# A change to a kernel

A Trainium2 kernel in raw Bass. Each change is traced through the code before it is run; then its result is given, and at the end why.

## The inputs

The reference program's inputs, by name, type and shape:

~~~text
x: float32 [1, 2048, 256]
ctx_768: float32 [1, 1601, 192]
L0_attn_Wr: float32 [1024, 256]
L0_attn_br: float32 [1024]
L0_attn_Wk: float32 [1024, 256]
L0_attn_bk: float32 [1024]
L0_attn_Wv: float32 [1024, 256]
L0_attn_bv: float32 [1024]
L0_attn_Wo: float32 [256, 1024]
L0_attn_bo: float32 [256]
L0_attn_time_decay: float32 [1024]
L0_attn_U: float32 [1024]
L0_xattn_ln1_g: float32 [256]
L0_xattn_ln1_b: float32 [256]
L0_xattn_ln2_g: float32 [192]
L0_xattn_ln2_b: float32 [192]
L0_xattn_Wq: float32 [256, 256]
L0_xattn_bq: float32 [256]
L0_xattn_Wk: float32 [192, 256]
L0_xattn_bk: float32 [256]
L0_xattn_Wv: float32 [192, 256]
L0_xattn_bv: float32 [256]
L0_xattn_Wo: float32 [256, 256]
L0_xattn_bo: float32 [256]
L0_ffn_w1: float32 [1024, 256]
L0_ffn_conv_w: float32 [1024, 1, 3]
L0_ffn_conv_b: float32 [1024]
L0_ffn_w2: float32 [256, 1024]
~~~

## The kernel

This version passes the check below. Parts that the changes do not touch are left out, as marked.

~~~python
import math
from contextlib import ExitStack
import concourse.bass as bass
from concourse import mybir
F32 = mybir.dt.float32
F16 = mybir.dt.float16
ALU = mybir.AluOpType
ACT = mybir.ActivationFunctionType
AX_X = mybir.AxisListType.X
P = 128
T, C, HC = 2048, 256, 1024
TK, D2, E = 1601, 192, 256
CH = 512
NCH = T // CH
TPC = CH // P
NT = T // P
HT = T // 2
KC = C // P
CT = HC // P
NU = NCH * CT
KT = -(-TK // P)
KTAIL = TK - (KT - 1) * P
NX = NCH * KT
DB = D2 - P
KEY_CHUNKS = [(k, min(CH, TK - k)) for k in range(0, TK, CH)]
XS = 16.0
WS = 64.0
PS = XS * WS
RND = 1.5 * 2.0 ** 23
LN_EPS = 1e-5
QMAX = 127.0
_EPS = math.exp(-1 / 12)
EPS_RKV = (_EPS / 2.0, _EPS + 0.3 * 1 / 11, _EPS)
EXP_LO, EXP_HI = math.exp(-20.0), math.exp(10.0)
LN_SEED = 4
def bank_uses():
    last = len(KEY_CHUNKS) - 1
    def query(j):
        return ([[("zT", j, h)] for h in range(2)] + [[("qk", j, m)] for m in range(2)]
                + [[("peak", j, t, kc)] if kc < last - 1 else [("peak", j, t, kc), ("peak", j, t, last)]
                   for t in range(TPC) for kc in range(last)] + [[("shift", j, 0)]])
    first = query(0)
    plan = {(-2, 0): sum(first[:2], []), (-2, 1): sum(first[2:4], []), (-1, 0): sum(first[4:-1], []), (-1, 1): first[-1]}
    for j in range(NCH):
        if j + 1 < NCH:
            spots = [(k, h) for k in range(3, KT) for h in range(2)]
            uses = query(j + 1)
            for spot, use in zip(spots[:len(uses) - 1] + [(KT - 1, 0)], uses):
                plan.setdefault((j * KT + spot[0], spot[1]), []).extend(use)
        if j:
            for h in range(2):
                plan.setdefault((j * KT + 9 + h, 0), []).append(("xqT", j - 1, h))
    plan.setdefault((KT + 10, 0), []).append(("wmean", 0, 0))
    for c in range(CT):
        for h in range(2):
            plan.setdefault(((NCH - 1) * KT + 1 + c, h), []).append(("hidden", h, c))
    plan.setdefault(((NCH - 1) * KT + 11, 0), []).append(("edge", 0, 0))
    plan[(NX + 1, 0)] = [("xqT", NCH - 1, h) for h in range(2)]
    n, table, used = 0, {}, {bank: 0 for bank in range(2, 6)}
    for spot in sorted(plan):
        table[spot] = []
        for use in plan[spot]:
            bank = 2 + n % 4 if spot[0] < 0 else 4 + n % 2
            table[spot].append((bank, used[bank], *use))
            used[bank] += 1
            n += 1
    return table
USES = bank_uses()
WHERE = {use[2:]: use[:2] for uses in USES.values() for use in uses}
USED = {bank: 1 + max(use[1] for uses in USES.values() for use in uses if use[0] == bank) for bank in range(2, 6)}
SCORE_BANK = 6
def decoder_layer(nc, a, out):
    with ExitStack() as ctx:
        def sb(name, shape, dt=F32):
            return ctx.enter_context(nc.sbuf_tensor(name, shape, dt))
# ... lines 76 to 86 left out
        w1q = sb("w1q", [P, KC, HC], F16)
        w2q = sb("w2q", [P, CT, C], F16)
# ... lines 89 to 92 left out
        ffs = sb("ffs", [P, 12])
        edge = sb("edge", [P, 3, CT])
        qsc = sb("qsc", [P, 4, 16])
        REG = 38400
        reg = sb("reg", [P, REG])
        at = [0]
        def take(n, dt=F32):
            words = n if dt == F32 else n // 2
            v = reg[:, at[0]:at[0] + words]
            at[0] += words
            assert at[0] <= REG, at[0]
            return v if dt == F32 else v.bitcast(dt)
# ... lines 105 to 117 left out
        NS = 4
# ... lines 119 to 131 left out
        WQ, WQT, WOX, WKT, WVT, WK = (xw[:, i] for i in range(6))
# ... lines 133 to 164 left out
        w1raw = take(KC * HC)
        w2raw = take(CT * C)
        wrnd = take(KC * HC)
# ... lines 168 to 170 left out
        n16 = take(CT * T, F16).rearrange("p (c n) -> p c n", c=CT)
# ... lines 172 to 180 left out
        ps = ctx.enter_context(nc.psum_tensor("ps", [P, 8, CH], F32))
        def ps16(bank):
            return ps[:, bank, :].bitcast(F16)
        def flat(bank, n=4):
            return ps[:, bank:bank + n, :].rearrange("p b n -> p (b n)")
        BR, BK, BV, BU, NBR, BKU, BVP = (cols[:, CT * i:CT * (i + 1)] for i in range(7))
        G1, B1, G2, B2, BQ, BKX, BVX, KB, QB, QKB, G1S, G2S = (xcols[:, 2 * i:2 * i + 2] for i in range(12))
        CB = xcols[:, 24:25]
        class Sems(dict):
            def __missing__(self, name):
                self[name] = ctx.enter_context(nc.semaphore(name))
                return self[name]
        S = Sems()
        for name in ("d_wrkv d_xt0 d_xt1 d_cols d_xw d_rows d_ctx d_x d_td d_wo d_fc d_w1 d_out "
                     "idents ones ctx_zero ramp_made td_zero xt_zero x_plus_bo "
                     "w_hi w_ready dec_ready ramp_ready colprep "
                     "ctx_var ctx_seed kblk_ready kt_ps kt_ready "
                     "kq_ps kq_ready m2_ps wvo_copied vb_ps xw_scaled xw_hi xw_ready v_ps v_sum v_hi v_ready "
                     "xi_u xi_s xi_hi xi_ready "
                     "k_ps kw_ps v_mm r_ps eu_out e_out er_out eu_clip e_clip "
                     "euv_out ev_out cume_out cumev_out carry b_out a_out y_read d_done l_out r_out g_out ghi glo "
                     "wo_ps dve_step y_var y_seed x1_done "
                     "q_var q_seed z_out z_hi z_lo bank2_filled bank3_filled bank4_filled bank5_filled bank2_read bank3_read bank4_read bank5_read q_out q_hi q_lo shift_ready "
                     "s_ps p_out p_hi p_lo pv_ps pv_read p_const x2_var x2_seed x2_done "
                     "a_conv a_silu a_abs a_max b_mid b_conv b_silu b_abs b_max w_sum w_tern xq_out xq_hi xq_lo h_ps a_mid hm_ps hs_dv sb_ps "
                     "sb_out m_pool n_ready o_ps o_read o_var0 o_var1 o_seed0 o_seed1 o_scale o_ready").split():
            S[name]
        def used(eng, what, use):
            bank, n = WHERE[use]
            eng.wait_ge(S[f"bank{bank}_{what}"], n + 1)
        def hidden(c, j):
            return h2[:, j // 2, c, (j % 2) * CH:(j % 2 + 1) * CH]
        block = ctx.enter_context(nc.Block())
        @block.sync
        def _(eng):
            def load(dst, src, done):
                eng.dma_start(dst, src).then_inc(S[done], 16)
            def load_xt(j):
                lo, hi = (1 if j == 0 else 0), (CH + 1 if j == NCH - 1 else CH + 2)
                load(xtc[:, j % 2, :, lo:hi],
                     a["xT"].rearrange("(k p) n -> p k n", p=P)[:, :, j * CH - 1 + lo:j * CH - 1 + hi], f"d_xt{j % 2}")
# ... lines 222 to 243 left out
        def _(eng):
# ... lines 245 to 262 left out
            def interpolate_low(j, i):
                n = 3 * j + i
                eng.wait_ge(S["xi_hi"], n + 1)
                eng.tensor_tensor(xi[1][:, j % 2, i], xint[n % 2], xi[0][:, j % 2, i], ALU.subtract).then_inc(S["xi_ready"], 1)
            def z_low(j):
                eng.wait_ge(S["z_hi"], j + 1)
                eng.tensor_tensor(zh[:, 1], z1, zh[:, 0], ALU.subtract).then_inc(S["z_lo"], 1)
            for u in range(NU + 2):
                if u == CT * (NCH - 2):
# ... lines 272 to 284 left out
                if 0 <= v < NU:
                    eng.wait_ge(S["ghi"], v + 1)
                    if v >= 3:
                        eng.wait_ge(S["wo_ps"], v - 2)
                    eng.tensor_tensor(g16[1][:, v % 3], euv_a[:, v % NS], g16[0][:, v % 3], ALU.subtract).then_inc(S["glo"], 1)
                if u < NU:
                    eng.wait_ge(S["cumev_out"], u + 1)
                    eng.tensor_tensor(euv_a[:, s], cum_ev[:, c, 0:CH], euv_a[:, s], ALU.add).then_inc(S["a_out"], 1)
                if u < CT * (NCH - 1) and 3 <= u % CT < 6:
                    interpolate_low(u // CT + 1, u % CT - 3)
                if u == NU - 3:
                    z_low(0)
            for n in range(NX):
                j, k = divmod(n, KT)
                s = n % 3
                eng.wait_ge(S["p_hi"], n + 1)
                if n >= 3:
                    eng.wait_ge(S["pv_ps"], n - 2)
                eng.tensor_tensor(p16[1][:, s], p32[:, s], p16[0][:, s], ALU.subtract).then_inc(S["p_lo"], 1)
                if k == (2 if j == 0 else 1) and j + 1 < NCH:
                    z_low(j + 1)
                if k == 6 and j:
                    eng.wait_ge(S["xq_hi"], j)
                    eng.tensor_tensor(xqh[:, 1], xq32, xqh[:, 0], ALU.subtract).then_inc(S["xq_lo"], 1)
            for j in range(NCH):
                eng.wait_ge(S["sb_out"], j + 1)
                for c in range(CT - POOL_TILES, CT):
                    h = hidden(c, j)
                    eng.tensor_tensor(h, h, sbc[:, j * CH:(j + 1) * CH], ALU.mult).then_inc(S["m_pool"], 1)
        @block.scalar
        def _(eng):
            eng.preload_act_table_set("natural_log_exp_and_others")
            def load(dst, src, done):
                eng.dma_start(dst, src).then_inc(S[done], 16)
            eng.wait_ge(S["ctx_zero"], 1)
            load(ctx32[:, 0:KT - 1], a["ctx"][0:(KT - 1) * P].rearrange("(k p) n -> p k n", p=P), "d_ctx")
# ... lines 321 to 332 left out
            def seeds(which, n, var, done, count):
                eng.wait_ge(S[var], count + 1)
                eng.activation(lnw[:, which, 1, 0:n], lnw[:, which, 0, 0:n], ACT.Ln).then_inc(S[done], 1)
                eng.wait_ge(S[done], 2 * count + 1)
                eng.activation(lnw[:, which, 1, 0:n], lnw[:, which, 1, 0:n], ACT.Exp, scale=-0.5).then_inc(S[done], 1)
# ... lines 338 to 355 left out
            def interpolate(j, i):
                b, n = j % 2, 3 * j + i
                if i == 0:
                    eng.wait_ge(S[f"d_xt{b}"], 16 * (j // 2 + 1))
                if n:
                    eng.wait_ge(S["xi_s"], n)
                eng.activation(xtmp, xtc[:, b, :, 2:CH + 2], ACT.Copy, scale=XS * (1.0 - EPS_RKV[i])).then_inc(S["xi_u"], 1)
            def interpolate_high(j, i):
                b, n = j % 2, 3 * j + i
                eng.wait_ge(S["xi_s"], n + 1)
                if j >= 2:
                    eng.wait_ge(S["r_ps"], CT * (j - 1))
                eng.activation(xi[0][:, b, i], xint[n % 2], ACT.Copy).then_inc(S["xi_hi"], 1)
            for i in range(3):
                interpolate(0, i)
                interpolate_high(0, i)
            eng.wait_ge(S["colprep"], 3)
            eng.wait_ge(S["v_ready"], KT)
            def bank_step(spot):
                for bank, n, kind, j, i, *kc in USES.get(spot, ()):
                    b = j % 2
                    if kind in ("peak", "wmean", "edge"):
                        continue
                    if kind == "hidden":
                        eng.wait_ge(S["w_tern"], 1)
                    eng.wait_ge(S[f"bank{bank}_filled"], n + 1)
                    if kind == "zT":
                        eng.activation(zT[:, i], ps16(bank).rearrange("p (k n) -> p k n", k=KC), ACT.Copy).then_inc(S[f"bank{bank}_read"], 1)
                    elif kind == "qk":
                        if 2 * j + i >= 2:
                            eng.wait_ge(S["q_lo"], 2 * j + i - 1)
                        eng.activation(q64[:, i], ps[:, bank], ACT.Identity, bias=QKB[:, i:i + 1], scale=WS / PS).then_inc(S[f"bank{bank}_read"], 1)
                        eng.wait_ge(S[f"bank{bank}_read"], n + 1)
                        if j >= 2:
                            eng.wait_ge(S["s_ps"], KT * (j - 1))
                        eng.activation(qT[:, b, 2 * i], q64[:, i], ACT.Copy).then_inc(S["q_hi"], 1)
                    elif kind == "shift":
                        eng.activation(qT[DB:P, b, 3], ps16(bank)[DB:P, 0:CH], ACT.Copy).then_inc(S[f"bank{bank}_read"], 1)
                    elif kind == "xqT":
                        eng.activation(xqT[:, i, :, j * CH:(j + 1) * CH],
                                       ps16(bank).rearrange("p (k n) -> p k n", k=KC), ACT.Copy).then_inc(S[f"bank{bank}_read"], 1)
                    elif kind == "hidden":
                        eng.activation(hidden(i, j), ps[:, bank], ACT.Identity, bias=ffc[:, i, 3:4],
                                       scale=ffc[:, i, 1:2]).then_inc(S["a_mid"], 1)
            def z_high(j):
                eng.wait_ge(S["z_out"], TPC * (j + 1))
                if j:
                    for h in range(2):
                        used(eng, "filled", ("zT", j - 1, h))
                eng.activation(zh[:, 0], z1, ACT.Copy).then_inc(S["z_hi"], 1)
            def xq_high(j):
                eng.wait_ge(S["xq_out"], j + 1)
                if j:
                    for h in range(2):
                        used(eng, "filled", ("xqT", j - 1, h))
                eng.activation(xqh[:, 0], xq32, ACT.Copy).then_inc(S["xq_hi"], 1)
            for u in range(NU + 2):
                c = u % CT
# ... lines 414 to 485 left out
            def silu_a(c):
                if c == 0:
                    eng.wait_ge(S["a_conv"], 1)
                eng.activation(h2[:, 0, c], h2[:, 0, c], ACT.Silu).then_inc(S["a_silu"], 1)
                eng.wait_ge(S["a_silu"], c + 1)
                if c >= 2:
                    eng.wait_ge(S["a_max"], c)
                eng.activation(habs[:, 2 + c % 2], h2[:, 0, c], ACT.Abs).then_inc(S["a_abs"], 1)
            def middle_b(c):
                eng.wait_ge(S["h_ps"], c + 1)
                eng.activation(h2[:, 1, c], flat(2 * (c % 4), 2), ACT.Identity, bias=ffc[:, c, 3:4],
                               scale=ffc[:, c, 1:2]).then_inc(S["b_mid"], 1)
            def silu_b(c):
                eng.wait_ge(S["b_conv"], c + 1)
                eng.activation(h2[:, 1, c], h2[:, 1, c], ACT.Silu).then_inc(S["b_silu"], 1)
                eng.wait_ge(S["b_silu"], c + 1)
                if c == 2:
                    eng.wait_ge(S["a_max"], CT + 1)
                if c >= 4:
                    eng.wait_ge(S["b_max"], c - 2)
                eng.activation(habs[:, c % 4], h2[:, 1, c], ACT.Abs).then_inc(S["b_abs"], 1)
            def scales_out(j):
                eng.wait_ge(S["sb_ps"], j + 1)
                eng.activation(sbc[:, j * CH:(j + 1) * CH], ps[:, 4 + j], ACT.Copy).then_inc(S["sb_out"], 1)
            seeds(0, TPC, "x2_var", "x2_seed", NCH - 1)
            for c in range(2):
                silu_a(c)
            xq_high(NCH - 1)
            for c in range(2, 4):
                silu_a(c)
            bank_step((NX + 1, 0))
            for c in range(CT):
                middle_b(c)
                if c < 4:
                    silu_a(c + 4)
                else:
                    silu_b(c - 4)
            silu_b(4)
            silu_b(5)
            scales_out(0)
# ... lines 526 to 539 left out
        def _(eng):
            count = [0]
            def then(ins):
                count[0] += 1
                ins.then_inc(S["dve_step"], 1)
                eng.wait_ge(S["dve_step"], count[0])
            def ts(out, in0, s1, op0, s2=None, op1=None):
                if op1 is None:
                    return eng.tensor_scalar(out, in0, s1, None, op0)
                return eng.tensor_scalar(out, in0, s1, s2, op0, op1)
            def stt(out, in0, scalar, in1, op0, op1, **kw):
                return eng.scalar_tensor_tensor(out=out, in0=in0, scalar=scalar, in1=in1, op0=op0, op1=op1, **kw)
            def moments(which, tiles, var):
                n = len(tiles)
                for t, tile in enumerate(tiles):
                    last = eng.bn_stats(stats[:, which, t], tile)
                then(last)
                for t in range(n):
                    last = eng.bn_aggr(mv[:, which, t], stats[:, which, t])
                then(last)
                ts(lnw[:, which, 0, 0:n], mv[:, which, 0:n, 1], LN_EPS, ALU.add).then_inc(S[var], 1)
            def inv_sqrt(which, n, seed, count_, scale=1.0):
                w = lnw[:, which]
                eng.wait_ge(S[seed], 2 * count_ + 2)
                then(eng.tensor_tensor(w[:, 2, 0:n], w[:, 1, 0:n], w[:, 1, 0:n], ALU.mult))
                then(eng.tensor_tensor(w[:, 2, 0:n], w[:, 2, 0:n], w[:, 0, 0:n], ALU.mult))
                then(ts(w[:, 2, 0:n], w[:, 2, 0:n], -0.5 * scale, ALU.mult, 1.5 * scale, ALU.add))
                then(eng.tensor_tensor(w[:, 3, 0:n], w[:, 2, 0:n], w[:, 1, 0:n], ALU.mult))
            def normalise(out, in_, which, t):
                return ts(out, in_, mv[:, which, t, 0:1], ALU.subtract, lnw[:, which, 3, t:t + 1], ALU.mult)
# ... lines 570 to 607 left out
            eng.tensor_tensor(kblk[:, :, 1], ctx32[:, :, 0:P], kblk[:, :, 0], ALU.subtract)
            eng.tensor_tensor(kblk[:, :, 2, DB:P], ctx32[:, :, P:D2], kblk[:, :, 2, 0:DB], ALU.subtract).then_inc(S["kblk_ready"], 1)
            eng.wait_ge(S["m2_ps"], 1)
            for k in range(2):
# ... lines 612 to 624 left out
            eng.tensor_tensor(qkw[:, 1], m232, qkw[:, 0], ALU.subtract)
            eng.tensor_tensor(wvw[:, 1], v32, wvw[:, 0], ALU.subtract).then_inc(S["xw_ready"], 1)
            eng.wait_ge(S["vb_ps"], 1)
            then(eng.tensor_tensor(vbias, ps[:, 5, 0:C], row_box, ALU.add))
            then(ts(vbias, vbias, XS, ALU.mult))
            for i in range(3):
                eng.wait_ge(S["w_hi"], i + 1)
                stt(wrkv[1][:, i], w32[:, i], WS, wrkv[0][:, i], ALU.mult, ALU.subtract).then_inc(S["w_ready"], 1)
            eng.wait_ge(S["w_hi"], 4)
            stt(wo[1], wo32, WS, wo[0], ALU.mult, ALU.subtract).then_inc(S["w_ready"], 1)
            for k in range(KT):
                eng.wait_ge(S["v_ps"], k + 1)
# ... lines 637 to 639 left out
                if k:
                    eng.wait_ge(S["v_hi"], k)
                    eng.tensor_tensor(vals[:, 1, k - 1, 0:C], vrow[:, (k - 1) % 2], vals[:, 0, k - 1, 0:C],
                                      ALU.subtract).then_inc(S["v_ready"], 1)
            eng.wait_ge(S["v_hi"], KT)
            eng.tensor_tensor(vals[:, 1, KT - 1, 0:C], vrow[:, (KT - 1) % 2], vals[:, 0, KT - 1, 0:C],
                              ALU.subtract).then_inc(S["v_ready"], 1)
            eng.wait_ge(S["v_ready"], KT)
            def interpolate(j, i):
                b, n = j % 2, 3 * j + i
                eng.wait_ge(S["xi_u"], n + 1)
                if n >= 2:
                    eng.wait_ge(S["xi_ready"], n - 1)
                stt(xint[n % 2], xtc[:, b, :, 0:CH], XS * EPS_RKV[i], xtmp, ALU.mult, ALU.add).then_inc(S["xi_s"], 1)
            for c_ in (cum_e, cum_ev):
                eng.memset(c_[:, :, 0:1], 0.0).then_inc(S["carry"], 1)
            for i in range(3):
                interpolate(0, i)
                eng.wait_ge(S["xi_hi"], i + 1)
                eng.tensor_tensor(xi[1][:, 0, i], xint[i % 2], xi[0][:, 0, i], ALU.subtract).then_inc(S["xi_ready"], 1)
            def y_out(j):
                eng.wait_ge(S["wo_ps"], CT * (j + 1))
                eng.wait_ge(S["x_plus_bo"], TPC * (j + 1))
                for h in range(2):
                    tiles = xres[:, TPC * j + 2 * h:TPC * j + 2 * h + 2].rearrange("p t n -> p (t n)")
                    stt(tiles, ps[:, 6 + h], 1 / PS, tiles, ALU.mult, ALU.add).then_inc(S["y_read"], 1)
            def y_moments(j):
                eng.wait_ge(S["y_read"], 2 * (j + 1))
                if j:
                    eng.wait_ge(S["x1_done"], j)
                moments(0, [xres[:, TPC * j + t] for t in range(TPC)], "y_var")
            def x1_out(j):
                inv_sqrt(0, TPC, "y_seed", j)
                for t in range(TPC):
                    tile = xres[:, TPC * j + t]
                    last = normalise(tile, tile, 0, t)
                last.then_inc(S["x1_done"], 1)
            def z_moments(j):
                eng.wait_ge(S["x1_done"], j + 1)
                moments(1, [xres[:, TPC * j + t] for t in range(TPC)], "q_var")
            def z_rows(j):
                inv_sqrt(1, TPC, "q_seed", j, XS)
                if j:
                    eng.wait_ge(S["z_lo"], j)
                for t in range(TPC):
                    normalise(z1[:, t], xres[:, TPC * j + t], 1, t).then_inc(S["z_out"], 1)
                eng.wait_ge(S["z_out"], TPC * (j + 1))
                for t in range(TPC):
                    then(stt(cprod, z1[:, t], 1.0, cvec[:, :], ALU.mult, ALU.mult, accum_out=cm[:, 0, t:t + 1]))
            def bank_step(spot):
                for bank, n, kind, j, i, *kc in USES.get(spot, ()):
                    b = j % 2
                    if kind == "qk":
                        eng.wait_ge(S["q_hi"], 2 * j + i + 1)
                        h = P if i == 0 else DB
                        eng.tensor_tensor(qT[0:h, b, 2 * i + 1], q64[0:h, i], qT[0:h, b, 2 * i], ALU.subtract).then_inc(S["q_lo"], 1)
                    elif kind == "peak":
                        t, (kc,) = i, kc
                        eng.wait_ge(S[f"bank{bank}_filled"], n + 1)
                        eng.tensor_reduce(peak[:, t, kc:kc + 1], ps[:, bank, 0:KEY_CHUNKS[kc][1]], AX_X, ALU.max).then_inc(S[f"bank{bank}_read"], 1)
                        if (t, kc) == (TPC - 1, len(KEY_CHUNKS) - 1):
                            for kc_ in range(len(KEY_CHUNKS)):
                                used(eng, "read", ("peak", j, t, kc_))
                            then(eng.tensor_reduce(cm[:, 1], peak, AX_X, ALU.max))
                            then(ts(cm[:, 2], cm[:, 0], CB, ALU.add))
                            then(eng.tensor_tensor(cm[:, 3], cm[:, 1], cm[:, 2], ALU.add))
                            then(eng.tensor_tensor(cm[:, 4], cm[:, 2], cm[:, 3], ALU.subtract))
                            then(ts(cm[:, 5], cm[:, 4], 1 / XS, ALU.mult))
                            then(eng.tensor_copy(shift16[:, :, DB], cm[:, 5]))
                            eng.tensor_tensor(shift16[:, :, DB + 1], cm[:, 5], shift16[:, :, DB], ALU.subtract).then_inc(S["shift_ready"], 1)
                    elif kind == "wmean":
                        eng.wait_ge(S[f"bank{bank}_filled"], n + 1)
                        then(ts(ffs[:, 2:4], ps[:, bank, 0:2], 1.0 / (HC * C), ALU.mult, 1e-5, ALU.max))
                        eng.reciprocal(ffs[:, 4:6], ffs[:, 2:4]).then_inc(S[f"bank{bank}_read"], 1)
                    elif kind == "hidden":
                        y, h = hidden(i, j), ps[:, bank]
                        eng.wait_ge(S["a_mid"], 2 * i + j + 1)
                        stt(y[:, 1:CH], h[:, 0:CH - 1], ffc[:, i, 0:1], y[:, 1:CH], ALU.mult, ALU.add)
                        if j:
                            before = hidden(i, j - 1)[:, CH - 1:CH]
                            used(eng, "read", ("hidden", j - 1, i))
                            stt(y[:, 0:1], edge[:, j - 1, i:i + 1], ffc[:, i, 0:1], y[:, 0:1], ALU.mult, ALU.add)
                            stt(before, h[:, 0:1], ffc[:, i, 2:3], before, ALU.mult, ALU.add)
                        then(eng.tensor_copy(edge[:, j, i:i + 1], h[:, CH - 1:CH]))
                        stt(y[:, 0:CH - 1], h[:, 1:CH], ffc[:, i, 2:3], y[:, 0:CH - 1], ALU.mult, ALU.add).then_inc(S[f"bank{bank}_read"], 1)
                    elif kind == "edge":
                        eng.wait_ge(S[f"bank{bank}_filled"], n + 1)
                        eng.tensor_tensor(edge[:, 2], ps[:, bank, 0:CT], ffc[:, :, 2], ALU.mult).then_inc(S[f"bank{bank}_read"], 1)
                        used(eng, "read", ("edge", 0, 0))
                        used(eng, "read", ("hidden", 1, CT - 1))
                        eng.tensor_tensor(h2[:, 0, :, HT - 1], h2[:, 0, :, HT - 1], edge[:, 2], ALU.add).then_inc(S["a_conv"], 1)
            for u in range(NU + 2):
                j, c = divmod(u, CT)
# ... lines 733 to 737 left out
                if u < NU:
                    s, vb = u % NS, 3 * (u % 2) + 1
                    eng.wait_ge(S["eu_out"], u + 1)
                    ts(eu_b[:, s], eu_b[:, s], EXP_HI, ALU.min, EXP_LO, ALU.max).then_inc(S["eu_clip"], 1)
                    eng.wait_ge(S["v_mm"], u + 1)
                    if u >= NS:
# ... lines 744 to 772 left out
                if u < NU:
                    eng.wait_ge(S["e_out"], u + 1)
                    ts(e_sl[:, u % 2], e_sl[:, u % 2], EXP_HI, ALU.min, EXP_LO, ALU.max).then_inc(S["e_clip"], 1)
                    eng.wait_ge(S["e_clip"], u + 1)
                    if u >= 2:
# ... lines 778 to 791 left out
            def quantise_rows(j):
                rows = xres[:, TPC * j:TPC * (j + 1)]
                then(eng.tensor_reduce(qsc[:, 0, 0:TPC], rows, AX_X, ALU.max, apply_absolute_value=True))
                then(ts(qsc[:, 0, 0:TPC], qsc[:, 0, 0:TPC], 1e-5, ALU.max))
                eng.reciprocal(qsc[:, 1, 0:TPC], qsc[:, 0, 0:TPC])
                then(ts(qsc[:, 2, 0:TPC], qsc[:, 0, 0:TPC], XS / QMAX, ALU.mult))
                then(ts(qsc[:, 1, 0:TPC], qsc[:, 1, 0:TPC], QMAX, ALU.mult))
                if j:
                    eng.wait_ge(S["xq_lo"], j)
                for t in range(TPC):
                    last = ts(xq32[:, t], rows[:, t], qsc[:, 1, t:t + 1], ALU.mult, RND, ALU.add)
                then(last)
                then(ts(xq32, xq32, RND, ALU.subtract, QMAX, ALU.min))
                for t in range(TPC):
                    last = ts(xq32[:, t], xq32[:, t], qsc[:, 2, t:t + 1], ALU.mult)
                last.then_inc(S["xq_out"], 1)
            def weight_step(i):
                raw, dst, m = ((w1raw, w1q, 0), (w2raw, w2q, 1))[i // 3]
                if i % 3 == 0:
                    then(ts(wrnd, raw, ffs[:, 4 + m:5 + m], ALU.mult, RND, ALU.add))
                elif i % 3 == 1:
                    then(ts(wrnd, wrnd, RND, ALU.subtract, 1.0, ALU.min))
                else:
                    then(ts(dst[:, :, :].rearrange("p k n -> p (k n)"), wrnd, -1.0, ALU.max))
            bank_step((-1, 0))
            bank_step((-1, 1))
            y_out(NCH - 1)
            y_moments(NCH - 2)
            z_moments(1)
            x1_out(NCH - 2)
            def pv_out(j):
                eng.wait_ge(S["pv_ps"], KT * (j + 1))
                then(eng.reciprocal(rsum, ps[:, 0:TPC, C]))
                for t in range(TPC):
                    tile = xres[:, TPC * j + t]
                    last = stt(tile, ps[:, t, 0:C], rsum[:, t:t + 1], tile, ALU.mult, ALU.add)
                last.then_inc(S["pv_read"], 1)
                eng.wait_ge(S["pv_read"], j + 1)
                moments(0, [xres[:, TPC * j + t] for t in range(TPC)], "x2_var")
            def x2_out(j):
                inv_sqrt(0, TPC, "x2_seed", j)
                for t in range(TPC):
                    tile = xres[:, TPC * j + t]
                    last = normalise(tile, tile, 0, t)
                last.then_inc(S["x2_done"], 1)
                eng.wait_ge(S["x2_done"], j + 1)
            for n in range(NX + 2):
# ... lines 839 to 843 left out
                if n == 3:
                    x1_out(NCH - 1)
                if k == 1 and j:
                    pv_out(j - 1)
                if k == 3 and j:
                    x2_out(j - 1)
                if k == 4 and j:
                    quantise_rows(j - 1)
                bank_step((n, 0))
                if k == Z_EARLY and j + 2 < NCH:
                    z_moments(j + 2)
                if j == 1 and k == 8:
                    eng.wait_ge(S["d_w1"], 32)
                    eng.tensor_reduce(ffs[:, 0:1], w1raw, AX_X, ALU.add, apply_absolute_value=True)
                    eng.tensor_reduce(ffs[:, 1:2], w2raw, AX_X, ALU.add, apply_absolute_value=True).then_inc(S["w_sum"], 1)
                if j == 2 and 6 <= k < 12:
                    weight_step(k - 6)
                if j == 2 and k == 12:
                    eng.wait_ge(S["d_fc"], 16)
                    for c in range(CT):
                        last = ts(ffc[:, c, 0:3], ffc[:, c, 0:3], ffs[:, 2:3], ALU.mult, 1 / XS, ALU.mult)
                    last.then_inc(S["w_tern"], 1)
                    eng.wait_ge(S["w_tern"], 1)
                bank_step((n, 1))
            x2_out(NCH - 1)
            quantise_rows(NCH - 1)
            def conv_b(c):
                h, y = flat(2 * (c % 4), 2), h2[:, 1, c]
                eng.wait_ge(S["b_mid"], c + 1)
                stt(y[:, 1:HT], h[:, 0:HT - 1], ffc[:, c, 0:1], y[:, 1:HT], ALU.mult, ALU.add)
                then(stt(y[:, 0:1], edge[:, 1, c:c + 1], ffc[:, c, 0:1], y[:, 0:1], ALU.mult, ALU.add))
                stt(y[:, 0:HT - 1], h[:, 1:HT], ffc[:, c, 2:3], y[:, 0:HT - 1], ALU.mult, ALU.add).then_inc(S["b_conv"], 1)
            def max_a(c):
                eng.wait_ge(S["a_abs"], c + 1)
                eng.wait_ge(S["a_max"], c + 1)
                eng.tensor_tensor(hmax[:, 0:HT], habs[:, 2 + c % 2], hmax[:, 0:HT], ALU.max).then_inc(S["a_max"], 1)
            def max_b(c):
                eng.wait_ge(S["b_abs"], c + 1)
                eng.wait_ge(S["b_max"], c + 1)
                eng.tensor_tensor(hmax[:, HT:T], habs[:, c % 4], hmax[:, HT:T], ALU.max).then_inc(S["b_max"], 1)
            def token_scales(j):
                t4 = slice(TPC * j, TPC * (j + 1))
                eng.wait_ge(S["hm_ps"], j + 1)
                then(eng.tensor_reduce(qsc[:, 0, t4], ps[:, j].rearrange("p (t n) -> p t n", t=TPC), AX_X, ALU.max))
                then(ts(qsc[:, 0, t4], qsc[:, 0, t4], 1e-5, ALU.max))
                eng.reciprocal(qsc[:, 1, t4], qsc[:, 0, t4])
                then(ts(qsc[:, 2, t4], qsc[:, 0, t4], ffs[:, 3:4], ALU.mult, 1 / QMAX, ALU.mult))
                then(ts(qsc[:, 1, t4], qsc[:, 1, t4], QMAX, ALU.mult))
                if j >= 2:
                    eng.wait_ge(S["sb_ps"], j - 1)
                for t in range(TPC):
                    last = eng.tensor_copy(sfull[:, j % 2, t], qsc[:, 1, TPC * j + t:TPC * j + t + 1].to_broadcast([P, P]))
                last.then_inc(S["hs_dv"], 1)
            def round_hidden(j):
                cs, fs = slice(j * CH, (j + 1) * CH), slice((j % 2) * CH, (j % 2 + 1) * CH)
                m = CT - POOL_TILES
                eng.wait_ge(S["sb_out"], j + 1)
                for c in range(m):
                    last = eng.tensor_tensor(hidden(c, j), hidden(c, j), sbc[:, cs], ALU.mult)
                then(last)
                eng.tensor_scalar(n16[:, 0:m, cs], h2[:, j // 2, 0:m, fs], RND, RND, ALU.add, ALU.subtract)
                eng.wait_ge(S["m_pool"], POOL_TILES * (j + 1))
                eng.tensor_scalar(n16[:, m:CT, cs], h2[:, j // 2, m:CT, fs], RND, RND,
                                  ALU.add, ALU.subtract).then_inc(S["n_ready"], 1)
            def onto_residual(j):
                w = j % 2
                eng.wait_ge(S["o_ps"], j + 1)
                for t in range(TPC):
                    tile = xres[:, TPC * j + t]
                    src = ps[:, j + 4 * (t // 2), (t % 2) * C:(t % 2 + 1) * C]
                    last = stt(tile, src, qsc[:, 2, TPC * j + t:TPC * j + t + 1], tile, ALU.mult, ALU.add)
                then(last)
                if j >= 2:
                    eng.wait_ge(S["o_ready"], TPC * (j - 1))
                moments(w, [xres[:, TPC * j + t] for t in range(TPC)], f"o_var{w}")
            def last_scale(j):
                w = j % 2
                inv_sqrt(w, TPC, f"o_seed{w}", j // 2)
                stt(lnw[:, w, 2, 0:TPC], mv[:, w, 0:TPC, 0], -1.0, lnw[:, w, 3, 0:TPC], ALU.mult, ALU.mult).then_inc(S["o_scale"], 1)
            eng.memset(hmax[:, 0:HT], 0.0).then_inc(S["a_max"], 1)
            eng.memset(hmax[:, HT:T], 0.0).then_inc(S["b_max"], 1)
            max_a(0)
            eng.wait_ge(S["xq_hi"], NCH)
            eng.tensor_tensor(xqh[:, 1], xq32, xqh[:, 0], ALU.subtract).then_inc(S["xq_lo"], 1)
            max_a(1)
            max_a(2)
            for c in range(CT):
                conv_b(c)
                if c + 3 < CT:
                    max_a(c + 3)
            token_scales(0)
            token_scales(1)
            for c in range(6):
                max_b(c)
            round_hidden(0)
            for c in range(6, CT):
                max_b(c)
            token_scales(2)
            token_scales(3)
            round_hidden(1)
            onto_residual(0)
            round_hidden(2)
# ... lines 946 to 953 left out
        def _(eng):
            def mm(out_, lhsT, rhs, start, stop, loose=False):
                return eng.matmul(out_, lhsT, rhs, start=start, stop=stop, skip_group_check=loose)
            eng.wait_ge(S["d_rows"], 16 * 3)
# ... lines 958 to 982 left out
            mm(ps[:, 5, 0:C], bc[:, 2, 0], wvo32[:, 0], False, False)
            mm(ps[:, 5, 0:C], bc[0:DB, 2, 1], wvo32[0:DB, 1], False, True).then_inc(S["vb_ps"], 1)
            eng.wait_ge(S["idents"], 4)
            eng.wait_ge(S["kblk_ready"], 1)
# ... lines 987 to 993 left out
            for k in range(KT):
# ... lines 995 to 1002 left out
                mm(dst, parts[2], wvw[:, 0, 1], False, False)
                mm(dst, parts[2][0:DB], wvw[0:DB, 1, 1], False, True).then_inc(S["v_ps"], 1)
            def product(bank, i, u, done, need):
                j, c = divmod(u, CT)
# ... lines 1007 to 1017 left out
            def through_wo(u):
# ... lines 1019 to 1030 left out
                last.then_inc(S["wo_ps"], 1)
            def ffn_product(dst, c, tokens):
                m = 0
                for k in range(KC):
                    for h in range(2):
                        last = mm(dst, w1q[:, k, c * P:(c + 1) * P], xqT[:, h, k, tokens], m == 0, m == 3)
                        m += 1
                return last
            def bank_step(spot):
                for bank, n, kind, j, i, *kc in USES.get(spot, ()):
                    b = j % 2
                    if n:
                        eng.wait_ge(S[f"bank{bank}_read"], n)
                    if kind == "zT":
                        eng.wait_ge(S["z_lo"], j + 1)
                        for k in range(KC):
                            for t in range(TPC):
                                last = eng.transpose(ps16(bank)[:, k * CH + t * P:k * CH + (t + 1) * P],
                                                     zh[:, i, t, k * P:(k + 1) * P], ident16[:, :])
                    elif kind == "qk":
                        for h in range(2):
                            used(eng, "read", ("zT", j, h))
                        m = 0
                        for k in range(KC):
                            for hw, hx in ((0, 0), (0, 1), (1, 0)):
                                last = mm(ps[:, bank], qkw[:, hw, k, i * P:(i + 1) * P], zT[:, hx, k], m == 0, m == 5)
                                m += 1
                    elif kind == "peak":
                        t, (kc,) = i, kc
                        k0, w = KEY_CHUNKS[kc]
                        eng.wait_ge(S["q_hi"], 2 * j + 2)
                        q = slice(t * P, (t + 1) * P)
                        mm(ps[:, bank, 0:w], qT[:, b, 0, q], keysT[:, 0, k0:k0 + w], True, False)
                        last = mm(ps[:, bank, 0:w], qT[:, b, 2, q], keysT[:, 2, k0:k0 + w], False, True)
                    elif kind == "shift":
                        eng.wait_ge(S["shift_ready"], j + 1)
                        for t in range(TPC):
                            last = eng.transpose(ps16(bank)[:, t * P:(t + 1) * P], shift16[:, t], ident16[:, :])
                    elif kind == "xqT":
                        eng.wait_ge(S["xq_lo"], j + 1)
                        for k in range(KC):
                            for t in range(TPC):
                                last = eng.transpose(ps16(bank)[:, k * CH + t * P:k * CH + (t + 1) * P],
                                                     xqh[:, i, t, k * P:(k + 1) * P], ident16[:, :])
                    elif kind == "hidden":
                        eng.wait_ge(S["w_tern"], 1)
                        for h in range(2):
                            used(eng, "read", ("xqT", j, h))
                        last = ffn_product(ps[:, bank], i, slice(j * CH, (j + 1) * CH))
                    elif kind == "edge":
                        for h in range(2):
                            used(eng, "read", ("xqT", 2, h))
                        for c in range(CT):
                            last = ffn_product(ps[:, bank, c:c + 1], c, slice(HT, HT + 1))
                    elif kind == "wmean":
                        eng.wait_ge(S["w_sum"], 1)
                        last = mm(ps[:, bank, 0:2], ones32[:, :], ffs[:, 0:2], True, True)
                    last.then_inc(S[f"bank{bank}_filled"], 1)
            eng.wait_ge(S["dec_ready"], 1)
# ... lines 1090 to 1119 left out
            def scores(n):
                j, k = divmod(n, KT)
                b, w = j % 2, (KTAIL if k == KT - 1 else P)
                if k == 0:
                    eng.wait_ge(S["q_lo"], 2 * j + 2)
                    used(eng, "read", ("shift", j, 0))
                if n >= 2:
                    eng.wait_ge(S["p_out"], n - 1)
                for m, (kb, qb) in enumerate(((0, 0), (1, 0), (0, 1), (2, 2), (3, 3))):
                    last = mm(ps[0:w, SCORE_BANK + n % 2], keysT[:, kb, k * P:k * P + w], qT[:, b, qb], m == 0, m == 4)
                last.then_inc(S["s_ps"], 1)
            def weigh(n):
# ... lines 1132 to 1137 left out
                for t in range(TPC):
                    q = slice(t * P, (t + 1) * P)
                    for m, (hp, hv) in enumerate(((0, 0), (0, 1), (1, 0))):
                        last = mm(ps[:, t, 0:C + 1], p16[hp][0:w, s, q], vals[0:w, hv, k], k == 0 and m == 0,
                                  k == KT - 1 and m == 2)
                last.then_inc(S["pv_ps"], 1)
            eng.wait_ge(S["y_read"], 2 * NCH)
            for n in range(NX + 2):
                if n < NX:
                    scores(n)
                    bank_step((n, 0))
                if n >= 2:
                    weigh(n - 2)
                bank_step((n, 1))
            bank_step((NX + 1, 0))
            for bank, n in USED.items():
                eng.wait_ge(S[f"bank{bank}_read"], n)
            eng.wait_ge(S["w_tern"], 1)
            eng.wait_ge(S["p_out"], NX)
            for c in range(CT):
                if c >= 4:
                    eng.wait_ge(S["b_conv"], c - 3)
                for j in range(NCH // 2, NCH):
                    last = ffn_product(ps[:, 2 * (c % 4) + j % 2], c, slice(j * CH, (j + 1) * CH))
                last.then_inc(S["h_ps"], 1)
            def channel_max(j):
                for t in range(TPC):
                    last = eng.transpose(ps[:, j, t * P:(t + 1) * P], hmax[:, (TPC * j + t) * P:(TPC * j + t + 1) * P], ident32[:, :])
                last.then_inc(S["hm_ps"], 1)
            def spread_scales(j):
                eng.wait_ge(S["hs_dv"], j + 1)
                for t in range(TPC):
                    last = eng.transpose(ps[:, 4 + j, t * P:(t + 1) * P], sfull[:, j % 2, t], ident32[:, :])
                last.then_inc(S["sb_ps"], 1)
            eng.wait_ge(S["b_conv"], CT)
            for half, done in enumerate(("a_max", "b_max")):
                eng.wait_ge(S[done], CT + 1)
                for j in (2 * half, 2 * half + 1):
                    channel_max(j)
                for j in (2 * half, 2 * half + 1):
                    spread_scales(j)
            for j in range(NCH):
                eng.wait_ge(S["n_ready"], j + 1)
                for t in range(TPC):
                    dst = ps[:, j + 4 * (t // 2), (t % 2) * C:(t % 2 + 1) * C]
                    tok = slice(j * CH + t * P, j * CH + (t + 1) * P)
                    for c in range(CT):
                        last = mm(dst, n16[:, c, tok], w2q[:, c], c == 0, c == CT - 1)
                last.then_inc(S["o_ps"], 1)
POOL_TILES = 3
Z_EARLY = 11
LAG = 4
_OUT_SHAPE = (1, T, C)
def kernel(**inputs):
    import numpy as _np
    import concourse.bacc as _bacc
    from concourse import mybir as _mybir
    from concourse.bass_utils import run_bass_kernel_spmd as _run
    g = {n: _np.asarray(v) for n, v in inputs.items()}
    at, xa, ff = "L0_attn_", "L0_xattn_", "L0_ffn_"
    def columns(v):
        if v.shape[0] == D2:
            v = _np.concatenate([v, v[P:]])
        return v.reshape(-1, P).T
    def doubled(m):
        return _np.concatenate([m, m[..., P:]], axis=-1)
# ... lines 1204 to 1217 left out
    aps = {n: nc.dram_tensor(f"in_{n}", v.shape, _mybir.dt.from_np(v.dtype), kind="ExternalInput").ap()
           for n, v in arrays.items()}
    out = nc.dram_tensor("out_0", (T, C), _mybir.dt.float32, kind="ExternalOutput").ap()
# ... lines 1221 to 1224 left out
~~~

## The check

Each version is built for the chip and then run in the instruction-level simulator with its race detector on. The run must end, and the outputs must be finite and agree with the reference within bounds. A version can fail by a data race, a semaphore race, a deadlock, NaN or inf, wrong values, a read of memory that it has not written, or a refusal by the build. The simulator fills memory that was never written with NaN and refuses most reads of bytes that still belong to an earlier tile.

## Change 1, to the kernel above

~~~diff
--- before.py
+++ after.py
@@ -202,7 +202,7 @@
                      "wo_ps dve_step y_var y_seed x1_done "
                      "q_var q_seed z_out z_hi z_lo bank2_filled bank3_filled bank4_filled bank5_filled bank2_read bank3_read bank4_read bank5_read q_out q_hi q_lo shift_ready "
                      "s_ps p_out p_hi p_lo pv_ps pv_read p_const x2_var x2_seed x2_done "
-                     "a_conv a_silu a_abs a_max b_mid b_conv b_silu b_abs b_max w_sum w_tern xq_out xq_hi xq_lo h_ps a_mid hm_ps hs_dv sb_ps "
+                     "a_conv a_silu a_abs a_max b_mid b_conv b_silu b_abs b_max w_sum w_tern w_step taps xq_out xq_hi xq_lo h_ps a_mid hm_ps hs_dv sb_ps "
                      "sb_out m_pool n_ready o_ps o_read o_var0 o_var1 o_seed0 o_seed1 o_scale o_ready").split():
             S[name]
         def used(eng, what, use):
@@ -294,6 +294,16 @@
                     interpolate_low(u // CT + 1, u % CT - 3)
                 if u == NU - 3:
                     z_low(0)
+            def ternary(i):
+                raw, dst, m = ((w1raw, w1q, 0), (w2raw, w2q, 1))[i // 4]
+                q = slice((i % 4) * CH, (i % 4 + 1) * CH)
+                if i == 0:
+                    used(eng, "read", ("wmean", 0, 0))
+                eng.tensor_scalar(wrnd[:, q], raw[:, q], ffs[:, 4 + m:5 + m], RND, ALU.mult, ALU.add).then_inc(S["w_step"], 1)
+                eng.wait_ge(S["w_step"], 2 * i + 1)
+                eng.tensor_scalar(wrnd[:, q], wrnd[:, q], RND, 1.0, ALU.subtract, ALU.min).then_inc(S["w_step"], 1)
+                eng.wait_ge(S["w_step"], 2 * i + 2)
+                eng.tensor_scalar(dst[:, :, :].rearrange("p k n -> p (k n)")[:, q], wrnd[:, q], -1.0, None, ALU.max).then_inc(S["w_tern"], 1)
             for n in range(NX):
                 j, k = divmod(n, KT)
                 s = n % 3
@@ -303,12 +313,14 @@
                 eng.tensor_tensor(p16[1][:, s], p32[:, s], p16[0][:, s], ALU.subtract).then_inc(S["p_lo"], 1)
                 if k == (2 if j == 0 else 1) and j + 1 < NCH:
                     z_low(j + 1)
+                if j >= 2 and k in (3, 5, 8, 10):
+                    ternary(4 * (j - 2) + (3, 5, 8, 10).index(k))
                 if k == 6 and j:
                     eng.wait_ge(S["xq_hi"], j)
                     eng.tensor_tensor(xqh[:, 1], xq32, xqh[:, 0], ALU.subtract).then_inc(S["xq_lo"], 1)
             for j in range(NCH):
                 eng.wait_ge(S["sb_out"], j + 1)
-                for c in range(CT - POOL_TILES, CT):
+                for c in range(CT - POOL_TILES[j], CT):
                     h = hidden(c, j)
                     eng.tensor_tensor(h, h, sbc[:, j * CH:(j + 1) * CH], ALU.mult).then_inc(S["m_pool"], 1)
         @block.scalar
@@ -377,7 +389,7 @@
                     if kind in ("peak", "wmean", "edge"):
                         continue
                     if kind == "hidden":
-                        eng.wait_ge(S["w_tern"], 1)
+                        eng.wait_ge(S["taps"], 1)
                     eng.wait_ge(S[f"bank{bank}_filled"], n + 1)
                     if kind == "zT":
                         eng.activation(zT[:, i], ps16(bank).rearrange("p (k n) -> p k n", k=KC), ACT.Copy).then_inc(S[f"bank{bank}_read"], 1)
@@ -511,9 +523,9 @@
             for c in range(2):
                 silu_a(c)
             xq_high(NCH - 1)
+            bank_step((NX + 1, 0))
             for c in range(2, 4):
                 silu_a(c)
-            bank_step((NX + 1, 0))
             for c in range(CT):
                 middle_b(c)
                 if c < 4:
@@ -805,20 +817,6 @@
                 for t in range(TPC):
                     last = ts(xq32[:, t], xq32[:, t], qsc[:, 2, t:t + 1], ALU.mult)
                 last.then_inc(S["xq_out"], 1)
-            def weight_step(i):
-                raw, dst, m = ((w1raw, w1q, 0), (w2raw, w2q, 1))[i // 3]
-                if i % 3 == 0:
-                    then(ts(wrnd, raw, ffs[:, 4 + m:5 + m], ALU.mult, RND, ALU.add))
-                elif i % 3 == 1:
-                    then(ts(wrnd, wrnd, RND, ALU.subtract, 1.0, ALU.min))
-                else:
-                    then(ts(dst[:, :, :].rearrange("p k n -> p (k n)"), wrnd, -1.0, ALU.max))
-            bank_step((-1, 0))
-            bank_step((-1, 1))
-            y_out(NCH - 1)
-            y_moments(NCH - 2)
-            z_moments(1)
-            x1_out(NCH - 2)
             def pv_out(j):
                 eng.wait_ge(S["pv_ps"], KT * (j + 1))
                 then(eng.reciprocal(rsum, ps[:, 0:TPC, C]))
@@ -856,14 +854,12 @@
                     eng.wait_ge(S["d_w1"], 32)
                     eng.tensor_reduce(ffs[:, 0:1], w1raw, AX_X, ALU.add, apply_absolute_value=True)
                     eng.tensor_reduce(ffs[:, 1:2], w2raw, AX_X, ALU.add, apply_absolute_value=True).then_inc(S["w_sum"], 1)
-                if j == 2 and 6 <= k < 12:
-                    weight_step(k - 6)
-                if j == 2 and k == 12:
+                if j == 1 and k == 12:
                     eng.wait_ge(S["d_fc"], 16)
                     for c in range(CT):
                         last = ts(ffc[:, c, 0:3], ffc[:, c, 0:3], ffs[:, 2:3], ALU.mult, 1 / XS, ALU.mult)
-                    last.then_inc(S["w_tern"], 1)
-                    eng.wait_ge(S["w_tern"], 1)
+                    last.then_inc(S["taps"], 1)
+                    eng.wait_ge(S["taps"], 1)
                 bank_step((n, 1))
             x2_out(NCH - 1)
             quantise_rows(NCH - 1)
@@ -896,13 +892,13 @@
                 last.then_inc(S["hs_dv"], 1)
             def round_hidden(j):
                 cs, fs = slice(j * CH, (j + 1) * CH), slice((j % 2) * CH, (j % 2 + 1) * CH)
-                m = CT - POOL_TILES
+                m = CT - POOL_TILES[j]
                 eng.wait_ge(S["sb_out"], j + 1)
                 for c in range(m):
                     last = eng.tensor_tensor(hidden(c, j), hidden(c, j), sbc[:, cs], ALU.mult)
                 then(last)
                 eng.tensor_scalar(n16[:, 0:m, cs], h2[:, j // 2, 0:m, fs], RND, RND, ALU.add, ALU.subtract)
-                eng.wait_ge(S["m_pool"], POOL_TILES * (j + 1))
+                eng.wait_ge(S["m_pool"], sum(POOL_TILES[:j + 1]))
                 eng.tensor_scalar(n16[:, m:CT, cs], h2[:, j // 2, m:CT, fs], RND, RND,
                                   ALU.add, ALU.subtract).then_inc(S["n_ready"], 1)
             def onto_residual(j):
@@ -922,18 +918,20 @@
                 stt(lnw[:, w, 2, 0:TPC], mv[:, w, 0:TPC, 0], -1.0, lnw[:, w, 3, 0:TPC], ALU.mult, ALU.mult).then_inc(S["o_scale"], 1)
             eng.memset(hmax[:, 0:HT], 0.0).then_inc(S["a_max"], 1)
             eng.memset(hmax[:, HT:T], 0.0).then_inc(S["b_max"], 1)
-            max_a(0)
             eng.wait_ge(S["xq_hi"], NCH)
             eng.tensor_tensor(xqh[:, 1], xq32, xqh[:, 0], ALU.subtract).then_inc(S["xq_lo"], 1)
+            max_a(0)
             max_a(1)
             max_a(2)
             for c in range(CT):
                 conv_b(c)
                 if c + 3 < CT:
                     max_a(c + 3)
+            max_b(0)
             token_scales(0)
+            max_b(1)
             token_scales(1)
-            for c in range(6):
+            for c in range(2, 6):
                 max_b(c)
             round_hidden(0)
             for c in range(6, CT):
@@ -1073,7 +1071,7 @@
                                 last = eng.transpose(ps16(bank)[:, k * CH + t * P:k * CH + (t + 1) * P],
                                                      xqh[:, i, t, k * P:(k + 1) * P], ident16[:, :])
                     elif kind == "hidden":
-                        eng.wait_ge(S["w_tern"], 1)
+                        eng.wait_ge(S["w_tern"], 4)
                         for h in range(2):
                             used(eng, "read", ("xqT", j, h))
                         last = ffn_product(ps[:, bank], i, slice(j * CH, (j + 1) * CH))
@@ -1152,7 +1150,6 @@
             bank_step((NX + 1, 0))
             for bank, n in USED.items():
                 eng.wait_ge(S[f"bank{bank}_read"], n)
-            eng.wait_ge(S["w_tern"], 1)
             eng.wait_ge(S["p_out"], NX)
             for c in range(CT):
                 if c >= 4:
@@ -1169,6 +1166,16 @@
                 for t in range(TPC):
                     last = eng.transpose(ps[:, 4 + j, t * P:(t + 1) * P], sfull[:, j % 2, t], ident32[:, :])
                 last.then_inc(S["sb_ps"], 1)
+            def through_w2(j):
+                if j == 0:
+                    eng.wait_ge(S["w_tern"], 8)
+                eng.wait_ge(S["n_ready"], j + 1)
+                for t in range(TPC):
+                    dst = ps[:, j + 4 * (t // 2), (t % 2) * C:(t % 2 + 1) * C]
+                    tok = slice(j * CH + t * P, j * CH + (t + 1) * P)
+                    for c in range(CT):
+                        last = mm(dst, n16[:, c, tok], w2q[:, c], c == 0, c == CT - 1)
+                last.then_inc(S["o_ps"], 1)
             eng.wait_ge(S["b_conv"], CT)
             for half, done in enumerate(("a_max", "b_max")):
                 eng.wait_ge(S[done], CT + 1)
@@ -1176,15 +1183,11 @@
                     channel_max(j)
                 for j in (2 * half, 2 * half + 1):
                     spread_scales(j)
-            for j in range(NCH):
-                eng.wait_ge(S["n_ready"], j + 1)
-                for t in range(TPC):
-                    dst = ps[:, j + 4 * (t // 2), (t % 2) * C:(t % 2 + 1) * C]
-                    tok = slice(j * CH + t * P, j * CH + (t + 1) * P)
-                    for c in range(CT):
-                        last = mm(dst, n16[:, c, tok], w2q[:, c], c == 0, c == CT - 1)
-                last.then_inc(S["o_ps"], 1)
-POOL_TILES = 3
+                if half == 0:
+                    through_w2(0)
+            for j in range(1, NCH):
+                through_w2(j)
+POOL_TILES = (4, 5, 4, 4)
 Z_EARLY = 11
 LAG = 4
 _OUT_SHAPE = (1, T, C)
~~~

### Trace

1. The hunks in diff order.
 - Names `w_step` and `taps` join the semaphore list.
 - GpSimd gains `ternary(i)`: writes `wrnd` and `w1q`/`w2q`, reads `w1raw`/`w2raw` and `ffs`, increments `w_step` and `w_tern`.
 - GpSimd calls it at j >= 2, k in (3, 5, 8, 10). Its last loop takes `POOL_TILES[j]`.
 - ScalarE: the "hidden" wait moves from `w_tern` to `taps`.
 - ScalarE: `bank_step((NX + 1, 0))` moves ahead of `silu_a(2)` and `silu_a(3)`.
 - VectorE: `weight_step` is deleted, and in the same hunk six calls: `bank_step((-1, 0))`, `bank_step((-1, 1))`, `y_out(NCH - 1)`, `y_moments(NCH - 2)`, `z_moments(1)`, `x1_out(NCH - 2)`.
 - VectorE: the tap scaling moves to j == 1, k == 12, incrementing `taps`; the weight steps go.
 - VectorE: `round_hidden` uses `POOL_TILES[j]` and `sum(POOL_TILES[:j + 1])`.
 - VectorE tail: `max_a(0)` moves behind the last `xq_lo`; `max_b(0)` and `max_b(1)` move among the token scales.
 - TensorE: "hidden" waits `w_tern` >= 4, the plain `w_tern` wait goes, and `through_w2` is made a function with `through_w2(0)` issued before the second half.
 - `POOL_TILES` becomes (4, 5, 4, 4).

2. `ternary` indices. KC*HC = 2*1024 = 2048 and CT*C = 8*256 = 2048, so q runs over 0:512, 512:1024, 1024:1536, 1536:2048 of either raw buffer. i = 0..3 gives m = 0 and w1; i = 4..7 gives m = 1 and w2. At j = 2 the calls are i = 0..3, at j = 3 they are 4..7, so `w_tern` ends at 8 and `w_step` at 16. Waits inside are 2i+1 and 2i+2, matching the increments one engine makes in turn. Is `wrnd[:, q]` reused too early? i = 4 rewrites the slice that the last instruction of i = 0 reads. Core k serves the same 16 partitions of both and works in order, and more instructions and waits of GpSimd lie between; whether the detector wants an explicit wait for this write after read is left open at a low weight. All operands are SBUF, legal for GpSimd.

3. The scales for `ternary`. `ffs[:, 4:6]` is written by `eng.reciprocal(ffs[:, 4:6], ffs[:, 2:4])`, whose increment is the one that `used(eng, "read", ("wmean", 0, 0))` waits for. KT = ceil(1601/128) = 13, so wmean sits at spot (23, 0), which is j = 1, k = 10. The first ternary is at n = 29. The raw weights are loaded behind `d_w1`, which VectorE waits for before `w_sum`, which TensorE waits for before wmean. That chain closes.

4. `taps`. At n = 25 VectorE reads `ffs[:, 2:3]`, written at n = 23 under `then`. The first hidden spot is (3*13+1, 0) = (40, 0); ScalarE waits `taps` >= 1 before reading `ffc`. TensorE waits `w_tern` >= 4, reached at n = 26+10 = 36 of GpSimd, before n = 40. Closed by those waits.

5. The deleted VectorE calls. `weight_step` has a replacement, but do the six calls beneath it appear again anywhere? The diff's added lines contain no `y_out`, `y_moments`, `z_moments`, `x1_out` or `bank_step((-1, ...))`. The calls were made once, after the NU loop and before `for n in range(NX + 2)`. Each must be matched to its waits.

6. `y_out(j)` is the only printed writer of `y_read`: two increments per j, from `stt(tiles, ps[:, 6 + h], ...)`. Over j = 0..3 the total was 8. Without `y_out(3)` it is 6. TensorE has, just before its score loop, `eng.wait_ge(S["y_read"], 2 * NCH)`, that is 8. Could a left-out line in the NU loop already call `y_out(3)`? Then the earlier version would have applied `tiles = ps/PS + tiles` twice to the same residual rows, a wrong result in a version that passes. So the unseen lines make at most the calls for j = 0, 1, 2, and the wait for 8 is never met.

7. The peak banks give a second stop. `first = query(0)`: two zT on banks 2, 3 (n = 0), two qk on 4, 5 (n = 0), then (-1, 0) with 16 peak uses: KEY_CHUNKS has widths 512, 512, 512, 65, and 4 tiles times 4 chunks is 16. These go round banks 2..5 with n = 1..4. TensorE fills n = 1 of bank 2, then for n = 2 needs `bank2_read` >= 2. The zT read on ScalarE gives 1; the peak read is `eng.tensor_reduce(peak[:, t, kc:kc + 1], ...)` in VectorE's `bank_step`, now never called with spot (-1, 0). So `bank2_read` stays at 1. Where TensorE issues spot (-1, 0) is left out, but the scores need its result: `used(eng, "read", ("shift", 0, 0))`, and the shift transposes wait `shift_ready` >= 1, incremented only at the end of the peak reduction.

8. VectorE itself. Entering the n loop, at n = 3 `x1_out(3)` runs `inv_sqrt(0, 4, "y_seed", 3)`, waiting `y_seed` >= 8. That needs four `y_var` increments; `y_moments(2)` is gone, so at most three can come. VectorE halts there or earlier. GpSimd halts at n = 0 on `p_hi` >= 1, since no scores are computed, and ScalarE has no scores to exponentiate. No engine left running can raise `y_read`.

9. Does anything else break before the stop? The text of the program still builds: all names exist, and each tuple index `POOL_TILES[j]` has four entries, sums 4, 9, 13, 17, agreeing with GpSimd's counts. No new conflicting access is seen before the halt: VectorE's spots (0..2, h) hold no bank uses, because query(1) begins at k = 3.

10. The tail, briefly. `through_w2(0)` writes banks 0 and 4 after `n_ready` >= 1, which follows `sb_out` >= 1 (bank 4 read) and `token_scales(0)` (bank 0 read). `max_b(6)` and `max_b(7)` come after `round_hidden(0)` and do not feed it, so no cycle. ScalarE's earlier `bank_step((NX + 1, 0))` waits for fills that need `xq_lo` = 4, and VectorE now issues that before `max_a(0)`; `xq_hi` = 4 needs only `silu_a(0)` and `silu_a(1)`, whose `a_max` waits start at c = 2. Both close.

11. Weighing. The moved ternary rounding, the tap scaling and the tail order hold, with only the `wrnd` reuse left faintly open, at a point never reached. The deletion of the six VectorE calls is certain on every schedule: `y_read` tops out at 6 against a wait for 8, and the first query's peaks are never drained. The forecast is that all engines stand waiting and the run ends as a deadlock.

Verdict before the run: it deadlocks (chance of passing: 2 in 100).

### Result

The version deadlocked.

~~~text
DeadlockException: Deadlock detected!
simulate(): machine quiescent with 14 timeline(s) still parked — deadlock:
  Core 0: ACT waits for PE, PE waits for ACT.
  Core 0: ACT is stuck at I-1269 (Activation, kernel.py:405): bank2_filled (Sem179) is 2 and must be >= 6. PE I-5281 (Matmult, kernel.py:954) would add 1, but comes 2 instructions after I-5279, where PE is stuck; 3 more instructions would add to it.
  Core 0: PE is stuck at I-5279 (EventSemaphore, just before kernel.py:954): bank2_read (Sem183) is 1 and must be >= 2. ACT I-1269 (Activation, kernel.py:405) would add 1, b
~~~

## Trying a fix

Step 7 found this: PE's `bank2_read` is 1 and must be >= 2; ACT's `bank2_filled` is 2 and must be >= 6, the shift's count. The message is cut afterwards. The repair must restore all six VectorE calls in order before the `NX` loop, closing step 6's `y_read` too.

~~~diff
--- before.py
+++ after.py
@@ -818,4 +818,10 @@
                     last = ts(xq32[:, t], xq32[:, t], qsc[:, 2, t:t + 1], ALU.mult)
                 last.then_inc(S["xq_out"], 1)
+            bank_step((-1, 0))
+            bank_step((-1, 1))
+            y_out(NCH - 1)
+            y_moments(NCH - 2)
+            z_moments(1)
+            x1_out(NCH - 2)
             def pv_out(j):
                 eng.wait_ge(S["pv_ps"], KT * (j + 1))
~~~

The peak reads again raise `bank2_read` and lead to `shift_ready`, and `y_out(3)` brings `y_read` to 8. The `wrnd` reuse then runs for the first time: TensorE waits `w_tern` >= 4 at n = 40, before the `pv_ps` count of 40 that GpSimd needs at n = 42, so `ternary(4)` is ordered. The remaining risk is aliasing in the left-out buffer lines, now that the second weights are rounded during the hidden products; it weighs little. Chance of passing: 90 in 100.

The patched version failed with a data race.

~~~text
RaceCondition: Single-core race (core 0)
READ(reg) without proper synchronization with prior op WRITE(reg) which is Activation instruction #415, but this READ is only synchronized with Activation instructions through #414.
Prior Instruction I-1647 : ACT Activation wait:S[bank5_filled]>=42 out=[dt.float32@reg_set+2048:[[38400, 128], [1, 512]]] in=[dt.float32@ps_set+2560:[[4096, 128], [1, 512]], dt.float32@ffc_set+11:[[32, 128], [1, 1]], dt.float32@ffc_set+9:[[32, 128], [1, 1]], 0] func=ActivationFunctionType.Identity  update:S[a_mid]++1
[cut]
~~~

### A second try, on top of the first

The deadlock is gone; the first cause was right, and it hid this race. The printed ScalarE write covers `reg` columns 2048 to 2559; `ffc_set+11` is `ffc[:, 2, 3:4]`, so it is `hidden(2, 0)`, at n = 42. The reader is cut off. It is likely `ternary(4)`, also at n = 42: after two 2048-column weights from column 0, `w2raw[:, 0:512]` would share those columns. GpSimd knows ScalarE only through `p_hi`, and `w_tern` >= 4 covers only `w1raw`. The line `j >= 2` sets it off. All eight calls must end before the hidden products: place them in j = 2, make TensorE wait `w_tern` >= 8, and order the reuse of `wrnd`. A wait alone would deadlock or read overwritten weights.

~~~diff
--- before.py
+++ after.py
@@ -300,4 +300,6 @@
                 if i == 0:
                     used(eng, "read", ("wmean", 0, 0))
+                if i >= 4:
+                    eng.wait_ge(S["w_tern"], i - 3)
                 eng.tensor_scalar(wrnd[:, q], raw[:, q], ffs[:, 4 + m:5 + m], RND, ALU.mult, ALU.add).then_inc(S["w_step"], 1)
                 eng.wait_ge(S["w_step"], 2 * i + 1)
@@ -314,6 +316,6 @@
                 if k == (2 if j == 0 else 1) and j + 1 < NCH:
                     z_low(j + 1)
-                if j >= 2 and k in (3, 5, 8, 10):
-                    ternary(4 * (j - 2) + (3, 5, 8, 10).index(k))
+                if j == 2 and 3 <= k < 11:
+                    ternary(k - 3)
                 if k == 6 and j:
                     eng.wait_ge(S["xq_hi"], j)
@@ -1078,5 +1080,5 @@
                                                      xqh[:, i, t, k * P:(k + 1) * P], ident16[:, :])
                     elif kind == "hidden":
-                        eng.wait_ge(S["w_tern"], 4)
+                        eng.wait_ge(S["w_tern"], 8)
                         for h in range(2):
                             used(eng, "read", ("xqT", j, h))
~~~

The eight calls run at n = 29 to 36. TensorE waits for all eight before its first hidden fill at n = 40, and ScalarE writes `h2` only after a fill, so every read of the raw weights and of `wrnd` comes first. `w_tern` still ends at 8, and GpSimd needs nothing from the hidden products to reach 8. The risk is a different reader behind the cut, or a further fault in the tail. Chance of passing: 85 in 100.

The patched version passed the check.

The run confirms the two patches together, in the simulator and not on a chip. They cure both faults but give up rounding the second weights during j = 3. No run tested the `i - 3` wait alone. The reader was a guess at the cut part of the message, and the layout a guess at left-out lines. With `w1raw` at column 0, one 2048-column weight lies before `w2raw`, not two. "Only through `p_hi`" is false: GpSimd also waits for `xq_hi`. `w_tern` >= 4 also covers the use of `wrnd` in the first four calls. "All eight calls must" overstates: on the guessed layout the first write over `w2raw` is that of `hidden(2, 0)`, at n = 42.

## Why change 1 failed

For the deadlock the deciding rule comes from the code: a wait cannot pass when its increments are not issued. Before the change the six calls stood before `pv_out`. A chip would hang too: the Trainium skill's page on debugging hangs names unsatisfiable semaphore waits as a cause of hangs.

The race has a second rule: where two buffers share bytes, a write through the later one must be ordered, directly or through other waits, after the uses of those bytes by other engines through the earlier one. That the raw weights share bytes with `h2` is likely but not shown, since the layout is left out. Before the change `weight_step` ran at n = 32 to 37, and VectorE raised `w_tern` once at n = 38, behind all six steps. One flag therefore protected both raw weights and `wrnd` from the hidden products at n = 40. The change turned the flag into a count but let TensorE go on at half of it. The patched version finishes the reads first and waits for the full count.

The trace in hindsight. The forecast of a deadlock was right. Step 5 decided it by finding the six calls gone, and step 7 names the exact wait in the message. Step 11 puts `y_read` (6 against 8) first, but the message shows TensorE parked earlier, on the peaks; the `y_read` wait was not reached. It and the `y_seed` shortage in step 8 are further effects of the same deletion, and the patched version has neither. Step 6 infers the left-out `y_out` calls from the earlier version passing, and steps 7 and 8 lean on left-out lines for TensorE's issue order and VectorE's moments.

Step 11 is wrong that the moved rounding holds. Steps 2 to 4 follow its counts and flags but do not ask what else writes its buffers at j = 3. The first rerun showed a race with the write of `hidden(2, 0)`, and the reader, which is cut off, is likely the moved rounding. The `wrnd` reuse doubted in step 2 was already ordered: TensorE waits `w_tern` >= 4 at n = 40, and GpSimd at n = 42 needs `pv_ps` >= 40. In the patched version an explicit wait orders it.

To carry over. When a diff deletes calls, for instance beside a helper that has moved to another engine, list for each the semaphores it raises, and find the waits that still count on them. Where work moves to another time or engine, check what else uses the bytes of its buffers by then, and what orders the two.
